# A change to a kernel

A Trainium2 kernel in Tile for eight cores. Each change is traced through the code before it is run; then its result is given, and at the end why.

## The inputs

From the reference program:

~~~python
kernel_name = 'mk_early_fusion_d1_tok_img512_r4_da41ed'
~~~

The reference program's inputs, by name, type and shape, before any split over the cores:

~~~text
x: bfloat16 [128, 3, 176, 208]
txt: bfloat16 [128, 32, 128]
L0_tok_W: bfloat16 [128, 768]
L0_tok_b: bfloat16 [128]
L0_tok_cls_token: bfloat16 [1, 1, 128]
L0_tok_pos_emb: bfloat16 [1, 144, 1]
L0_attn_We1: bfloat16 [128, 256]
L0_attn_be1: bfloat16 [256]
L0_attn_We2: bfloat16 [256, 128]
L0_attn_be2: bfloat16 [128]
L0_attn_Wk1: bfloat16 [128, 256]
L0_attn_bk1: bfloat16 [256]
L0_attn_Wk2: bfloat16 [256, 128]
L0_attn_bk2: bfloat16 [128]
L0_ffn_Wr: bfloat16 [128, 8]
L0_ffn_W1: bfloat16 [8, 128, 512]
L0_ffn_b1: bfloat16 [8, 512]
L0_ffn_W2: bfloat16 [8, 512, 128]
L0_ffn_b2: bfloat16 [8, 128]
~~~

## The kernel

This version passes the check below. Parts that the changes do not touch are left out, as marked.

~~~python
from concourse import mybir, bass
from concourse.libnrt import PhysicalAddress, logical_to_physical_core_id
from concourse.kernels.custom_comms.operand import remote_transfer, DstId, get_peer_info
BF = mybir.dt.bfloat16
F32 = mybir.dt.float32
FP = mybir.dt.float16
U32 = mybir.dt.uint32
ALU = mybir.AluOpType
ACTF = mybir.ActivationFunctionType
AX = mybir.AxisListType
GROUPS = [list(range(8))]
NB = 16
NP = 8
T = 176
H = 88
E = 8
# ... lines 17 to 30 stand in the diff
def kernel(tc, ins, outs):
    nc = tc.nc
    x, txt, out = ins["x"], ins["txt"], outs[0]
    W, bias, cls, pos = (ins["L0_tok_" + n] for n in ("W", "b", "cls_token", "pos_emb"))
    We1, be1, We2, be2, Wk1, bk1, Wk2, bk2 = (
        ins["L0_attn_" + n] for n in ("We1", "be1", "We2", "be2", "Wk1", "bk1", "Wk2", "bk2"))
    Wr, W1, b1, W2, b2 = (ins["L0_ffn_" + n] for n in ("Wr", "W1", "b1", "W2", "b2"))
    PSUM = bass.MemoryType.PSUM
    pid = nc.partition_id()
    mm = nc.tensor.matmul
    import contextlib
    es = contextlib.ExitStack()
    with es:
        cp = es.enter_context(tc.tile_pool(name="const", bufs=1))
        ctile = lambda name, shape, dt: cp.tile(shape, dt, name=name)
        h2 = [ctile(f"h2_{k}", [H, 4, 128], F32) for k in range(NP)]
        xn2 = [ctile(f"xn2_{k}", [H, 4, 128], FP) for k in range(NP)]
        epsc = ctile("epsc", [128, 1], F32)
        nc.vector.memset(epsc[:], 1e-5)
        nc.scalar.preload_act_table_set("natural_log_exp_and_others")
        identF = ctile("identF", [128, 128], F32)
# ... lines 52 to 54 left out
        identB = ctile("identB", [128, 128], BF)
        nc.vector.tensor_copy(out=identB[:], in_=identF[:])
        identH = ctile("identH", [128, 128], FP)
# ... lines 58 to 60 left out
        Wt = ctile("Wt", [96, 8, 128], BF)
# ... lines 62 to 74 left out
        ones = ctile("ones", [128, 128], BF)
# ... lines 76 to 78 left out
        aux = ctile("aux", [67, NP, 128], BF)
        nc.vector.memset(aux[64:67], 1.0)
        sel = ctile("sel", [67, 2, T], BF)
# ... lines 82 to 87 left out
        nc.gpsimd.affine_select(out=sel[64:66, :, 0:144], in_=sel[64:66, :, 0:144], pattern=[[0, 2], [-1, 144]],
                                compare_op=ALU.is_ge, fill=0.0, base=1000, channel_multiplier=-1000)
        def wload(name, shape, dt, src, q):
            t = ctile(name, shape, dt)
            q.dma_start(out=t[:], in_=src)
            return t
        fp_ = es.enter_context(tc.tile_pool(name="ffn", bufs=1))
        ftile = lambda name, shape, dt: fp_.tile(shape, dt, name=name)
        W1s = ctile("W1s", [128, E, 512], BF)
        W2s = ctile("W2s", [128, E, 4, 128], BF)
        b1b = ctile("b1b", [128, E, 4], BF)
        b2b = ctile("b2b", [E, 128], BF)
        b2s = ctile("b2s", [128, E], F32)
        pmm = es.enter_context(tc.tile_pool(name="pmm", bufs=7, space=PSUM))
# ... lines 102 to 110 stand in the diff
                t = xp.tile([96, 2, 2288], BF, name="X")
                for bb in range(2):
                    for c in range(3):
                        src = x[2 * k + bb, c].rearrange("(pw p1) w -> p1 pw w", p1=16)
                        nc.sync.dma_start(out=t[c * 16:c * 16 + 16, bb].rearrange("p (a w) -> p a w", w=208), in_=src)
                        if k == 0:
                            nc.scalar.dma_start(out=t[48 + c * 16:64 + c * 16, bb].rearrange("p (a w) -> p a w", w=208)[:, :, 0:200],
                                                in_=src[:, :, 8:208])
                if k == 0:
                    X[k] = t
                    return
                tf = t.rearrange("p b w -> p (b w)")
                nc.sync.dma_start(out=tf[48:96, 0:4568], in_=tf[0:48, 8:4576])
                X[k] = t
# ... lines 125 to 131 left out
            We1s = wload("We1s", [128, 256], BF, We1[:, :], nc.scalar)
            Wk1s = wload("Wk1s", [128, 256], BF, Wk1[:, :], nc.scalar)
            We2s = wload("We2s", [128, 2, 128], BF, We2.rearrange("(p c) d -> p c d", c=2), nc.scalar)
            Wk2s = wload("Wk2s", [128, 2, 128], BF, Wk2.rearrange("(p c) d -> p c d", c=2), nc.scalar)
# ... lines 136 to 140 left out
            bv = ctile("bv", [128, 5], F32)
# ... lines 142 to 144 left out
            be2s = ctile("be2s", [H, 128], F32)
            nc.vector.tensor_copy(out=be2s[:], in_=be2b[:])
            KQ = []
# ... lines 148 to 155 left out
            WrG = ctile("WrG", [128, 16, 128], BF)
            nc.gpsimd.memset(WrG[:], 0.0)
            WrGf = WrG.rearrange("p g m -> p (g m)")
            for e in range(E):
                n = 15 * 129 + 1
                nc.gpsimd.tensor_copy(out=WrGf[:, e * 16:e * 16 + n:129],
                                      in_=Wrs[:, e:e + 1].broadcast_to([128, 16]))
            wps = pmm.tile([96, 8, 128], BF, name="mm")
# ... lines 164 to 166 left out
            nc.scalar.activation(out=Wp[:, :, 1], in_=Wv[:, 1], func=ACTF.Copy)
            for j2 in range(8):
                nc.tensor.transpose(wps[:, j2], Wp[:, j2].rearrange("d s c p -> d (s c p)"), identB[:])
            nc.vector.tensor_copy(out=Wt[:], in_=wps[:])
            embs_bufs = []
            for i in range(NEMB):
                t = ctile(f"embs{i}", [H, 4, 129], FP)
# ... lines 174 to 328 stand in the diff
                nc.sync.dma_start(out=b1b[:], in_=b1.rearrange("e (p c) -> p e c", c=4))
                nc.sync.dma_start(out=b2b[:], in_=b2[:, :])
            cand = [{}, {}]
            def cand_load(half):
                cd = cand[half]
                cd["L"] = [ftile(f"L{half}{r}", [128, T], F32) for r in range(3)]
                cd["V"] = ftile(f"V{half}", [128, J + 1], F32)
                cd["I"] = ftile(f"I{half}", [128, J], U32)
                nc.vector.tensor_copy(out=cd["L"][0][:], in_=LG[half][:])
            def cand_round(half, r):
                cd = cand[half]
                vs, cur = cd["V"][:, 8 * r:8 * r + 8], cd["L"][r]
                nc.vector.max(out=vs, in_=cur[:])
                if r + 1 < J // 8:
                    nc.vector.match_replace(out=cd["L"][r + 1][:], in_to_replace=vs, in_values=cur[:], imm_value=-3.0e38)
            def cand_index(half, r):
                cd = cand[half]
                nc.vector.max_index(out=cd["I"][:, 8 * r:8 * r + 8], in_max=cd["V"][:, 8 * r:8 * r + 8], in_values=cd["L"][r][:])
            def cand_send(half):
                cd = cand[half]
                idxb = cd["idx"] = ftile(f"idxb{half}", [128, J], BF)
                nc.vector.tensor_copy(out=idxb[:], in_=cd["I"][:])
                scratch = nc.dram_tensor(f"idx_scratch{half}", [16, E, J], BF)
                nc.sync.dma_start(out=scratch.rearrange("g e j -> e g j"), in_=idxb[:])
                rep_ = cd["rep"] = ftile("idxrep", [H, 8, E * J], BF)
                nc.sync.dma_start(out=rep_.rearrange("p g n -> p (g n)"), in_=scratch[8 * half:8 * half + 8].rearrange("g e j -> (g e j)")
                                  .unsqueeze(0).broadcast_to([H, 8 * E * J]))
                cd["P"] = [ftile(f"P{sx}", [H, 8, E, J], BF) for sx in range(2)]
                cd["XE"] = ftile(f"XE{half}", [128, E, 8, J], FP)
            def cand_onehot(half, sx):
# ... lines 359 to 423 stand in the diff
        V = cand[1]["V"] = None
        b1s = ftile("b1s", [128, E * 4], F32)
        eul = ftile("eul", [128, J], F32)
        nc.gpsimd.memset(eul[:], 2.718281828459045)
        YT = [ftile(f"YT{h_}", [128, 8, E, J], BF) for h_ in range(2)]
        S = [ftile(f"S{c}", [H, 4, 256], BF) for c in range(4)]
        RV = ftile("RV", [128, J + 1], F32)
# ... lines 431 to 433 left out
        def ffn_in(half, e):
            Hs = hid_[half, e] = sp.tile([128, 4, 8 * J], BF, name="Hs")
            for c2 in range(2):
                hp = pmm.tile([128, 2, 8 * J], F32, name="mm")
# ... lines 438 to 443 left out
        def ffn_out(half, e):
            if e % 2 == 0:
                yps[half, e // 2] = pmm.tile([128, 2, 8, J], F32, name="mm")
# ... lines 447 to 455 left out
            tp = pmm.tile([96, 4, 2, 128], BF, name="mm")
# ... lines 457 to 463 left out
        def scatter(k):
            half, c, kk = k // 4, k // 2, k % 2
            sc = pmm.tile([H, 4, 128], F32, name="mm")
# ... lines 467 to 486 left out
            mrow = plg.tile([128, 3, 128], F32, name="LG")
# ... lines 488 to 501 left out
        def search(r, lo, fst):
            cmp_ = sp.tile([128, NT, J], BF, name="cmp")
# ... lines 504 to 508 left out
            cs = plg.tile([128, NT], F32, name="LG")
# ... lines 510 to 516 left out
            nlo = sp.tile([128, 1], F32, name="nlo")
            nc.vector.scalar_tensor_tensor(out=nlo[:], in0=cnt[:], scalar=fst[:, r, 0:1], in1=lo[:], op0=ALU.mult, op1=ALU.add)
            return nlo
        with tc.manual_schedule(engines={EN.PE, EN.Activation, EN.DVE}):
            cand_load(1)
            V = cand[1]["V"]
# ... lines 523 to 527 left out
            bt = plg.tile([128, E], BF, name="LG")
# ... lines 529 to 533 left out
            with tc.collective(replica_groups=GROUPS, shared_outs=[RV[:]], sems=1) as cc:
                inc = cc.remote_dma_broadcast_einops(RV[:], V[:], remote_sem=cc.sems[0],
# ... lines 536 to 558 left out
            zs = pmm.tile([128, 1], F32, name="mm")
# ... lines 560 to 598 left out
            wcp = plg.tile([96, 2, 16], F32, name="LG")
# ... lines 600 to 605 left out
            fp1 = plg.tile([128, 1], F32, name="LG")
# ... lines 607 to 610 left out
            scatter(0)
            scatter(1)
            FS = ftile("FS", [128, 1], F32)
            nc.vector.tensor_copy(out=FS[:], in_=fp1[:])
            weigh(0, 1)
            ffn_out(1, 1)
            ffn_in(1, 3)
# ... lines 618 to 634 stand in the diff
            ffn_out(1, 6)
            ffn_out(1, 7)
            ffn_evac(1, 3)
            weigh(1, 0)
            weigh(1, 1)
# ... lines 640 to 646 stand in the diff
                    inc = cc.remote_dma_broadcast_einops(RL[:], Lf[:], remote_sem=cc.sems[0],
                                                         rearrange="R (S b) t -> S (R b) t", sizes={"b": 16})
                    cc.wait_inc(cc.sems[0], inc, acquire=[RL[:]])
                mx = dp.tile([128, 2], F32, name="mx")
                nc.vector.tensor_reduce(out=mx[:, 0:1], in_=RL[:], axis=AX.X, op=ALU.max)
                nc.vector.tensor_reduce(out=mx[:, 1:2], in_=RL[:], axis=AX.X, op=ALU.min, negate=True)
                md = dp.tile([128, 2, 128], F32, name="md")
                nc.vector.tensor_tensor(out=md[:], in0=identF[:].unsqueeze(1).broadcast_to([128, 2, 128]),
                                        in1=mx[:].unsqueeze(2).broadcast_to([128, 2, 128]), op=ALU.mult)
                mr = pmm.tile([128, 2, 128], F32, name="mm")
                mm(mr[:], lhsT=onesF[:], rhs=md[:], start=True, stop=True)
                g_ = dp.tile([128, 2], F32, name="g_")
                nc.vector.reduce_max(out=g_[:], in_=mr[:], axis=AX.X)
                lo = dp.tile([128, 1], F32, name="lo")
                nc.vector.tensor_scalar(out=lo[:], in0=g_[:, 1:2], scalar1=-1.0, scalar2=None, op0=ALU.mult)
                rng = dp.tile([128, 1], F32, name="rng")
                nc.vector.tensor_tensor(out=rng[:], in0=g_[:, 0:1], in1=g_[:, 1:2], op=ALU.add)
                for r in range(6):
                    fs = d2.tile([128, NT], F32, name="fs")
                    nc.vector.tensor_scalar(out=fs[:], in0=frac[:, 0], scalar1=rng[:], scalar2=float(NT + 1) ** -r, op0=ALU.mult, op1=ALU.mult)
                    cmp_ = d2.tile([128, NT, T], BF, name="cmp")
                    nc.vector.scalar_tensor_tensor(out=cmp_[:], in0=RL[:].unsqueeze(1).broadcast_to([128, NT, T]), scalar=lo[:],
                                                   in1=fs[:].unsqueeze(2).broadcast_to([128, NT, T]), op0=ALU.subtract, op1=ALU.is_ge)
                    cn = d2.tile([128, NT], BF, name="cn")
                    with nc.allow_low_precision(reason="counts up to 176 are exact"):
                        nc.vector.tensor_reduce(out=cn[:], in_=cmp_[:], axis=AX.X, op=ALU.add)
                    cs = pmm.tile([128, NT], F32, name="mm")
                    mm(cs[:], lhsT=ones[:], rhs=cn[:], start=True, stop=True)
                    ge = d2.tile([128, NT], F32, name="ge")
                    cnt = d2.tile([128, 1], F32, name="cnt")
                    nc.vector.tensor_scalar(out=ge[:], in0=cs[:], scalar1=float(CAP) - 0.5, scalar2=0.0, op0=ALU.is_ge, op1=ALU.add,
                                            accum_out=cnt[:])
                    nlo = d2.tile([128, 1], F32, name="nlo")
                    nc.vector.scalar_tensor_tensor(out=nlo[:], in0=cnt[:], scalar=fs[:, 0:1], in1=lo[:], op0=ALU.mult, op1=ALU.add)
                    lo = nlo
                th = dp.tile([128, 1], F32, name="th")
                nc.vector.tensor_copy(out=th[:], in_=lo[:])
                TB = dp.tile([128, 1], F32, name="TB")
# ... lines 685 to 688 left out
                pe = dp.tile([128, T], F32, name="pe")
                nc.scalar.activation(out=pe[:], in_=Lf[:], func=ACTF.Exp, bias=nrm[:])
                ws = dp.tile([128, T], F32, name="ws")
                nc.vector.tensor_scalar(out=ws[:], in0=Lf[:], scalar1=TB[:], scalar2=RB[:, 0:1], op0=ALU.is_ge, op1=ALU.mult)
                nc.vector.tensor_tensor(out=ws[:], in0=ws[:], in1=pe[:], op=ALU.mult)
                wt = dp.tile([H, 2, E, 16], F32, name="wt")
                for sx in range(2):
                    wtp = pmm.tile([H, 128], F32, name="mm")
                    nc.tensor.transpose(wtp[:], ws[:, sx * H:(sx + 1) * H], identF[:])
                    nc.vector.tensor_copy(out=wt[:, sx].rearrange("p e g -> p (e g)"), in_=wtp[:])
                s8 = dp.tile([E, E, H], BF, name="s8")
                nc.vector.tensor_copy(out=s8[:], in_=identB[0:E, 0:E].unsqueeze(2).broadcast_to([E, E, H]))
                for k in range(NP):
                    xTp = pmm.tile([128, 4, H], FP, name="mm")
                    for i in range(4):
                        nc.tensor.transpose(xTp[:, i], xn2[k][:, i], identH[0:H, 0:H])
                    xT = d2.tile([128, 4, H], FP, name="xT")
                    nc.vector.tensor_copy(out=xT[:], in_=xTp[:])
                    acc = h2[k]
                    for e in range(E):
                        Hs = d2.tile([128, 4, 4, H], BF, name="Hd")
                        for c in range(4):
                            hp = pmm.tile([128, 4, H], F32, name="mm")
                            mm(hp[:], lhsT=W1s[:, e, c::4], rhs=xT[:], start=True, stop=True)
                            nc.scalar.activation(out=Hs[:, c], in_=hp[:], func=ACTF.Gelu, bias=b1s[:, 4 * e + c:4 * e + c + 1])
                        yp = pmm.tile([H, 4, 128], F32, name="mm")
# ... lines 715 to 718 left out
                        for i in range(4):
                            rho = 0 if i in (0, 3) else 1
                            sx = (0, 0, 1, 1)[i]
                            nc.vector.scalar_tensor_tensor(out=acc[:, i], in0=yp[:, i], scalar=wt[:, sx, e, 2 * k + rho:2 * k + rho + 1],
# ... lines 723 to 727 left out
        def emit(c):
            with tc.collective(replica_groups=GROUPS, shared_outs=[R[c][:]], sems=1, alternate_barrier_sems=True) as cc:
                for arm in tc.SwitchCoreId([EN.Pool, EN.SP], n=512):
                    me = arm.logical % 8
                    base = arm.logical - me
                    at = lambda r: PhysicalAddress.from_phys(logical_to_physical_core_id(base + r, arm.node_id_4), node_id=arm.node_id_4)
                    dst = at(0)
                    masks = [get_peer_info(at(r), dst).peer_dma_mask for r in range(8)]
                    if me:
                        cc.remote_dma_fused([remote_transfer(dst_ids=[DstId(rid=dst.rid, pnc=dst.pnc)], dma_engine_mask=masks[me],
                                                             remote_sem=cc.sems[0].sem, src=S[c][:], dst=R[c][:, me - 1])])
# ... lines 739 to 751 left out
        fp2 = plg.tile([128, 1], F32, name="LG")
# ... lines 753 to 758 left out
~~~

## The check

Each version is built for the chip and then run in the instruction-level simulator with its race detector on. The run must end, and the outputs must be finite and agree with the reference within bounds. A version can fail by a data race, a semaphore race, a deadlock, NaN or inf, wrong values, a read of memory that it has not written, or a refusal by the build. The simulator fills memory that was never written with NaN and refuses most reads of bytes that still belong to an earlier tile. Tile gives a tile its slot at its first write; tiles of one tag take their slots in the order in which the code first writes them, while other ready work may be reordered; a deadlock over slots is found when the kernel is built. The race detector takes semaphore waits and drains, with what follows from them, as order. Queue order serves between TensorE's matmuls and transposes, except in the row-tile case below; on another engine it does not order a compute instruction's write after an earlier compute instruction's read, whatever the distance. It also counts as data races, when nothing orders them, two engines on one PSUM bank and 32-partition quadrant, reads included; two matmuls from different row tiles of one tiling mode into one bank and quadrant; and two Pool instructions in which different Q7 cores both read or both write the same 16 partitions, the cores being counted from each operand's start partition. A wait on an engine's compute instruction covers its earlier compute instructions. Most reads of SBUF or PSUM bytes last written under another tensor's name are refused, padding included.

## Change 1, to the kernel above

~~~diff
--- before.py
+++ after.py
@@ -17,14 +17,72 @@
 J = 24
 NT = 15
 ROUNDS = 4
-NKQ = 3
+NW = 4
+NKQ = 4
 NEMB = 5
-ORDER = [16, 12, 0, 8, 13, 9, 5, 1, 14, 10, 6, 2, 15, 7, 11, 3, 4]
-SKEW = 4
 CAP = 1024
 def input_shard_spec():
     a = ("core_a", "core_b", "hbm")
     return {"x": (a, None, None, None), "txt": (a, None, None)}
+class Graph:
+    LAT = {"PE": 190, "ACT": 200, "DVE": 130, "POOL": 150, "NONE": 0}
+    def __init__(self, rings, psum, slots):
+        self.nodes, self.rings, self.psum, self.slots = [], rings, psum, slots
+        self.free = {e: 0.0 for e in self.LAT}
+        self.ring = [None] * slots
+        self.head = 0
+    def add(self, prio, opts, reads, writes, fn, after=0.0):
+        self.nodes.append(dict(prio=(prio, len(self.nodes)), opts=opts, reads=reads, writes=writes, fn=fn, after=after))
+    def run(self, slack=60):
+        writers, readers = {}, {}
+        for n in self.nodes:
+            for t in n["writes"]:
+                writers.setdefault(t, []).append(n)
+            for t in n["reads"]:
+                readers.setdefault(t, []).append(n)
+        for n in self.nodes:
+            d = []
+            for t in n["reads"]:
+                d += writers.get(t, [])
+            for t in n["writes"]:
+                base, k = t
+                if base in self.rings:
+                    old = (base, k - self.rings[base])
+                    d += readers.get(old, []) + writers.get(old, [])
+            n["deps"] = [m for m in d if m is not n]
+        todo, started = list(self.nodes), set()
+        while todo:
+            best = []
+            for n in todo:
+                if any("end" not in m for m in n["deps"]):
+                    continue
+                ready = max([n["after"]] + [m["end"] + (self.LAT[m["eng"]] if m["eng"] != "PE" or n["opts"][0][0] != "PE" else 0) for m in n["deps"]])
+                need = [t for t in n["writes"] if t[0] in self.psum and t not in started]
+                ok = True
+                for i, t in enumerate(need):
+                    old = self.ring[(self.head + i) % self.slots]
+                    if old is not None:
+                        rd = readers.get(old, []) + writers.get(old, [])
+                        if any("end" not in m for m in rd):
+                            ok = False
+                            break
+                        ready = max([ready] + [m["end"] + self.LAT[m["eng"]] for m in rd])
+                if not ok:
+                    continue
+                fin, st, eng = min((max(ready, self.free[e]) + c, max(ready, self.free[e]), e) for e, c in n["opts"])
+                best.append((st, n["prio"], fin, eng, n, need))
+            m0 = min(b[0] for b in best)
+            st, _, fin, eng, n, need = min((b for b in best if b[0] <= m0 + slack), key=lambda b: b[1])
+            for t in need:
+                started.add(t)
+                self.ring[self.head] = t
+                self.head = (self.head + 1) % self.slots
+            n["end"], n["eng"] = fin, eng
+            if eng != "NONE":
+                self.free[eng] = fin
+            todo.remove(n)
+            n["fn"](eng)
+        return max(self.free.values())
 def row_tiles(g):
     k, rho = divmod(g, 2)
     return (4 * k, 4 * k + 3) if rho == 0 else (4 * k + 1, 4 * k + 2)
@@ -102,9 +160,7 @@
         plg = es.enter_context(tc.tile_pool(name="plg", bufs=1, space=PSUM))
         ab = contextlib.ExitStack()
         with ab:
-            wp = ab.enter_context(tc.tile_pool(name="wp", bufs=2))
-            w3 = ab.enter_context(tc.tile_pool(name="w3", bufs=3))
-            w5 = ab.enter_context(tc.tile_pool(name="w5", bufs=4))
+            w5 = ab.enter_context(tc.tile_pool(name="w5", bufs=NW))
             xp = ab.enter_context(tc.tile_pool(name="xp", bufs=3))
             X = {}
             def load_x(k):
@@ -174,155 +230,176 @@
                 nc.vector.memset(t[:, :, 128:129], 1.0)
                 embs_bufs.append(t)
             LG = {}
-            def rstd_of(mv):
-                ln = w5.tile([H, 4], F32, name="ln")
-                nc.scalar.activation(out=ln[:], in_=mv[:, :, 1], func=ACTF.Ln, bias=epsc[0:H])
-                rs = w5.tile([H, 4], F32, name="rs")
-                nc.scalar.activation(out=rs[:], in_=ln[:], func=ACTF.Exp, scale=-0.5)
-                nm = w5.tile([H, 4], F32, name="nm")
-                nc.vector.scalar_tensor_tensor(out=nm[:], in0=mv[:, :, 0], scalar=-1.0, in1=rs[:], op0=ALU.mult, op1=ALU.mult)
-                return rs, nm
+            TS = {}
+            ENG = {"ACT": nc.scalar, "DVE": nc.vector, "POOL": nc.gpsimd}
+            rings = {n: NW for n in ("hTs", "hb", "xn", "xT", "hk", "he", "hb2", "AT0", "AT1", "dg0", "dg1", "x2T", "st", "mv", "ln", "rs", "nm",
+                                     "st2", "mv2", "ln2", "rs2", "nm2", "mx0", "mx1")}
+            rings.update({"KQ": NKQ, "em": NEMB})
+            G = Graph(rings, {"hT", "h", "xTp", "pk0", "pk1", "pe0", "pe1", "kp", "ep", "sc0", "sc1", "sT0", "sT1", "ot0", "ot1", "x2p", "gp", "qp"}, 7)
+            def tl(pool, k, name, shape, dt):
+                if (k, name) not in TS:
+                    TS[k, name] = pool.tile(shape, dt, name="mm" if pool is pmm else name)
+                return TS[k, name]
+            def scaled(eng, o, i, rs, nm):
+                if eng == "ACT":
+                    nc.scalar.activation(out=o, in_=i, func=ACTF.Identity, scale=rs, bias=nm)
+                else:
+                    ENG[eng].tensor_scalar(out=o, in0=i, scalar1=rs, scalar2=nm, op0=ALU.mult, op1=ALU.add)
+            def copy(eng, o, i):
+                if eng == "ACT":
+                    nc.scalar.activation(out=o, in_=i, func=ACTF.Copy)
+                else:
+                    ENG[eng].tensor_copy(out=o, in_=i)
+            def norm(k, sfx, src, srcname, dst, dstname):
+                T4 = lambda n, w: tl(w5, k, n + sfx, [H, 4, w] if w > 1 else [H, 4], F32)
+                def stats(eng, i0):
+                    for i in range(i0, i0 + 2):
+                        nc.vector.bn_stats(out=T4("st", 6)[:, i], in_=src()[:, i])
+                    for i in range(i0, i0 + 2):
+                        nc.vector.bn_aggr(out=T4("mv", 2)[:, i], in_=T4("st", 6)[:, i])
+                for i0 in (0, 2):
+                    G.add(k, [("DVE", 620)], [(srcname, k)], [("st" + sfx, k), ("mv" + sfx, k)], lambda e, i0=i0: stats(e, i0))
+                G.add(k, [("ACT", 190)], [("mv" + sfx, k)], [("ln" + sfx, k)],
+                      lambda e: nc.scalar.activation(out=T4("ln", 1)[:], in_=T4("mv", 2)[:, :, 1], func=ACTF.Ln, bias=epsc[0:H]))
+                G.add(k, [("ACT", 100)], [("ln" + sfx, k)], [("rs" + sfx, k)],
+                      lambda e: nc.scalar.activation(out=T4("rs", 1)[:], in_=T4("ln", 1)[:], func=ACTF.Exp, scale=-0.5))
+                G.add(k, [("DVE", 70)], [("mv" + sfx, k), ("rs" + sfx, k)], [("nm" + sfx, k)],
+                      lambda e: nc.vector.scalar_tensor_tensor(out=T4("nm", 1)[:], in0=T4("mv", 2)[:, :, 0], scalar=-1.0, in1=T4("rs", 1)[:],
+                                                               op0=ALU.mult, op1=ALU.mult))
+                for i in range(4):
+                    G.add(k, [("POOL", 421), ("DVE", 260), ("ACT", 290)], [(srcname, k), ("rs" + sfx, k), ("nm" + sfx, k)], [(dstname, k)],
+                          lambda e, i=i: scaled(e, dst()[:, i], src()[:, i], T4("rs", 1)[:, i:i + 1], T4("nm", 1)[:, i:i + 1]))
             def pair(k):
-                if k + 2 < NP:
-                    load_x(k + 2)
-                Xk = X.pop(k)
-                hT = pmm.tile([128, 2, T], F32, name="mm")
-                mm(hT[:], lhsT=aux[:, k], rhs=sel[:], start=True, stop=False)
-                Xv = Xk.rearrange("p b (n s) -> p b n s", s=16)
-                for j2 in range(8):
-                    mm(hT[:, :, 1:144], lhsT=Wt[:, j2], rhs=Xv[:, :, :, j2], start=False, stop=(j2 == 7))
-                hTs = wp.tile([128, 2, 2, H], F32, name="hTs")
-                nc.scalar.activation(out=hTs.rearrange("p b j t -> p b t j"), in_=hT.rearrange("p b (t j) -> p b t j", j=2), func=ACTF.Copy)
-                yield
-                h = pmm.tile([H, 4, 128], F32, name="mm")
-                for i in range(4):
-                    nc.tensor.transpose(h[:, i], hTs[:, i // 2, i % 2], identF[:])
-                hb = w5.tile([H, 4, 128], F32, name="hb")
-                nc.scalar.activation(out=hb[:], in_=h[:], func=ACTF.Copy)
-                yield
-                st = w5.tile([H, 4, 6], F32, name="st")
-                mv = w5.tile([H, 4, 2], F32, name="mv")
-                for i in range(4):
-                    nc.vector.bn_stats(out=st[:, i], in_=hb[:, i])
-                for i in range(4):
-                    nc.vector.bn_aggr(out=mv[:, i], in_=st[:, i])
-                yield
-                rs, nm = rstd_of(mv)
-                yield
-                xn = wp.tile([H, 4, 128], FP, name="xn")
-                for i in range(4):
-                    (nc.vector if i == 0 else nc.gpsimd).tensor_scalar(out=xn[:, i], in0=hb[:, i], scalar1=rs[:, i:i + 1],
-                                                                       scalar2=nm[:, i:i + 1], op0=ALU.mult, op1=ALU.add)
-                yield
-                xTp = pmm.tile([128, 4, H], FP, name="mm")
-                for i in range(4):
-                    nc.tensor.transpose(xTp[:, i], xn[:, i], identH[0:H, 0:H])
-                xT = wp.tile([128, 4, H], FP, name="xT")
-                nc.scalar.activation(out=xT[:], in_=xTp[:], func=ACTF.Copy)
-                yield
-                hid = {}
+                P = lambda n, shape, dt=F32: tl(pmm, k, n, shape, dt)
+                B = lambda n, shape, dt: tl(w5, k, n, shape, dt)
+                add = lambda *a, **kw: G.add(k, *a, **kw)
+                hT = lambda: P("hT", [128, 2, T])
+                hTs = lambda: B("hTs", [128, 2, 2, H], F32)
+                def tok(e):
+                    if k + 2 < NP:
+                        load_x(k + 2)
+                    if k == 5:
+                        load_ffn()
+                    Xk = X.pop(k)
+                    mm(hT()[:], lhsT=aux[:, k], rhs=sel[:], start=True, stop=False)
+                    Xv = Xk.rearrange("p b (n s) -> p b n s", s=16)
+                    for j2 in range(8):
+                        mm(hT()[:, :, 1:144], lhsT=Wt[:, j2], rhs=Xv[:, :, :, j2], start=False, stop=(j2 == 7))
+                add([("PE", 1370)], [], [("hT", k)], tok, after=4600.0 * k)
+                add([("ACT", 344), ("DVE", 440)], [("hT", k)], [("hTs", k)],
+                    lambda e: copy(e, hTs().rearrange("p b j t -> p b t j"), hT().rearrange("p b (t j) -> p b t j", j=2)))
+                h = lambda: P("h", [H, 4, 128])
+                hb = lambda: B("hb", [H, 4, 128], F32)
+                def htr(e):
+                    for i in range(4):
+                        nc.tensor.transpose(h()[:, i], hTs()[:, i // 2, i % 2], identF[:])
+                add([("PE", 540)], [("hTs", k)], [("h", k)], htr)
+                add([("ACT", 478), ("DVE", 600)], [("h", k)], [("hb", k)], lambda e: copy(e, hb()[:], h()[:]))
+                xn = lambda: B("xn", [H, 4, 128], FP)
+                norm(k, "", hb, "hb", xn, "xn")
+                xTp = lambda: P("xTp", [128, 4, H], FP)
+                xT = lambda: B("xT", [128, 4, H], FP)
+                def xtr(e):
+                    for i in range(4):
+                        nc.tensor.transpose(xTp()[:, i], xn()[:, i], identH[0:H, 0:H])
+                add([("PE", 190)], [("xn", k)], [("xTp", k)], xtr)
+                add([("ACT", 344), ("DVE", 440)], [("xTp", k)], [("xT", k)], lambda e: copy(e, xT()[:], xTp()[:]))
                 def mlp1(nm_, w, col):
-                    hs = w3.tile([128, 2, 4, H], FP, name="hid" + nm_)
-                    hid[nm_] = hs
-                    for c in range(2):
-                        hp = pmm.tile([128, 4, H], F32, name="mm")
-                        mm(hp[:], lhsT=w[:, c::2], rhs=xT[:], start=True, stop=True)
-                        if nm_ == "k" and c == 0:
-                            nc.vector.tensor_scalar(out=hs[:, c], in0=hp[:], scalar1=bv[:, col + c:col + c + 1], scalar2=0.0,
+                    hs = lambda: B("h" + nm_, [128, 2, 4, H], FP)
+                    def act(e, c):
+                        hp = P(f"p{nm_}{c}", [128, 4, H])
+                        if e == "DVE":
+                            nc.vector.tensor_scalar(out=hs()[:, c], in0=hp[:], scalar1=bv[:, col + c:col + c + 1], scalar2=0.0,
                                                     op0=ALU.add, op1=ALU.max)
                         else:
-                            nc.scalar.activation(out=hs[:, c], in_=hp[:], func=ACTF.Relu, bias=bv[:, col + c:col + c + 1])
-                mlp1("k", Wk1s, 2)
-                hb2 = w3.tile([H, 4, 128], F32, name="hb2")
-                nc.gpsimd.tensor_tensor(out=hb2[:], in0=hb[:], in1=be2s[:].unsqueeze(1).broadcast_to([H, 4, 128]), op=ALU.add)
-                yield
-                mlp1("e", We1s, 0)
-                kp = pmm.tile([128, 4, H], F32, name="mm")
-                for c in range(2):
-                    mm(kp[:], lhsT=Wk2s[:, c], rhs=hid["k"][:, c], start=(c == 0), stop=(c == 1))
+                            nc.scalar.activation(out=hs()[:, c], in_=hp[:], func=ACTF.Relu, bias=bv[:, col + c:col + c + 1])
+                    for c in range(2):
+                        add([("PE", 184)], [("xT", k)], [(f"p{nm_}{c}", k)],
+                            lambda e, c=c: mm(P(f"p{nm_}{c}", [128, 4, H])[:], lhsT=w[:, c::2], rhs=xT()[:], start=True, stop=True))
+                        add([("ACT", 438), ("DVE", 492)], [(f"p{nm_}{c}", k)], [("h" + nm_, k)], lambda e, c=c: act(e, c))
+                    return hs
+                hk = mlp1("k", Wk1s, 2)
                 Ks, Qs = KQ[k % NKQ]
-                nc.vector.tensor_scalar(out=Ks[0:64], in0=kp[0:64], scalar1=bv[0:64, 4:5], scalar2=None, op0=ALU.add)
-                nc.scalar.activation(out=Qs[0:64], in_=kp[64:128], func=ACTF.Identity, bias=bv[64:128, 4:5])
-                yield
-                ep = pmm.tile([H, 4, 128], F32, name="mm")
-                for i in range(4):
+                kp = lambda: P("kp", [128, 4, H])
+                def kpm(e):
                     for c in range(2):
-                        mm(ep[:, i], lhsT=hid["e"][:, c, i], rhs=We2s[:, c], start=(c == 0), stop=(c == 1))
+                        mm(kp()[:], lhsT=Wk2s[:, c], rhs=hk()[:, c], start=(c == 0), stop=(c == 1))
+                def biased(e, o, i, b):
+                    if e == "DVE":
+                        nc.vector.tensor_scalar(out=o, in0=i, scalar1=b, scalar2=None, op0=ALU.add)
+                    else:
+                        nc.scalar.activation(out=o, in_=i, func=ACTF.Identity, bias=b)
+                add([("PE", 368)], [("hk", k)], [("kp", k)], kpm)
+                add([("DVE", 492), ("ACT", 438)], [("kp", k)], [("KQ", k)], lambda e: biased(e, Ks[0:64], kp()[0:64], bv[0:64, 4:5]))
+                add([("ACT", 438)], [("kp", k)], [("KQ", k)], lambda e: biased(e, Qs[0:64], kp()[64:128], bv[64:128, 4:5]))
+                he = mlp1("e", We1s, 0)
+                hb2 = lambda: B("hb2", [H, 4, 128], F32)
+                ep = lambda: P("ep", [H, 4, 128])
                 em = embs_bufs[k % NEMB]
-                nc.scalar.activation(out=em[:, :, 0:128], in_=ep[:], func=ACTF.Copy)
-                scs = []
-                for bb in range(2):
-                    sc = pmm.tile([H, 2, T], F32, name="mm")
-                    scs.append(sc)
+                def epm(e):
+                    for i in range(4):
+                        for c in range(2):
+                            mm(ep()[:, i], lhsT=he()[:, c, i], rhs=We2s[:, c], start=(c == 0), stop=(c == 1))
+                sc = [lambda bb=bb: P(f"sc{bb}", [H, 2, T]) for bb in range(2)]
+                mx = [lambda bb=bb: B(f"mx{bb}", [H, 2], F32) for bb in range(2)]
+                dg = [lambda bb=bb: B(f"dg{bb}", [H, 2, H], BF) for bb in range(2)]
+                sT = [lambda bb=bb: P(f"sT{bb}", [H, 2, T]) for bb in range(2)]
+                AT = [lambda bb=bb: B(f"AT{bb}", [H, 2, T], FP) for bb in range(2)]
+                ot = [lambda bb=bb: P(f"ot{bb}", [H, 2, 129]) for bb in range(2)]
+                def scm(e, bb):
                     for jq in range(2):
-                        mm(sc[:, jq], lhsT=Qs[:, 2 * bb + jq], rhs=Ks[:, 2 * bb:2 * bb + 2], start=True, stop=True)
-                dgs, mxs = [], []
-                for bb in range(2):
-                    mx = w5.tile([H, 2], F32, name=f"mx{bb}")
-                    nc.vector.reduce_max(out=mx[:], in_=scs[bb][:], axis=AX.X)
-                    mxs.append(mx)
-                yield
-                for bb in range(2):
-                    mx = mxs[bb]
-                    dg = wp.tile([H, 2, H], BF, name=f"dg{bb}")
-                    dgs.append(dg)
+                        mm(sc[bb]()[:, jq], lhsT=Qs[:, 2 * bb + jq], rhs=Ks[:, 2 * bb:2 * bb + 2], start=True, stop=True)
+                def dgm(e, bb):
                     for jq in range(2):
-                        nc.gpsimd.tensor_scalar(out=dg[:, jq], in0=identB[0:H, 0:H], scalar1=mx[:, jq:jq + 1], scalar2=-1.0,
-                                                op0=ALU.mult, op1=ALU.mult)
-                yield
-                ATs = []
-                for bb in range(2):
-                    sT = pmm.tile([H, 2, T], F32, name="mm")
+                        ENG[e].tensor_scalar(out=dg[bb]()[:, jq], in0=identB[0:H, 0:H], scalar1=mx[bb]()[:, jq:jq + 1], scalar2=-1.0,
+                                             op0=ALU.mult, op1=ALU.mult)
+                def sTm(e, bb):
                     for jk in range(2):
-                        mm(sT[:, jk], lhsT=Ks[:, 2 * bb + jk], rhs=Qs[:, 2 * bb:2 * bb + 2], start=True, stop=False)
-                        mm(sT[:, jk], lhsT=ones[0:H, 0:H], rhs=dgs[bb][:], start=False, stop=True)
-                    AT = wp.tile([H, 2, T], FP, name=f"AT{bb}")
-                    nc.scalar.activation(out=AT[:], in_=sT[:], func=ACTF.Exp)
-                    ATs.append(AT)
-                yield
-                for bb in range(2):
-                    AT = ATs[bb]
-                    ot = pmm.tile([H, 2, 129], F32, name="mm")
+                        mm(sT[bb]()[:, jk], lhsT=Ks[:, 2 * bb + jk], rhs=Qs[:, 2 * bb:2 * bb + 2], start=True, stop=False)
+                        mm(sT[bb]()[:, jk], lhsT=ones[0:H, 0:H], rhs=dg[bb]()[:], start=False, stop=True)
+                def otm(e, bb):
                     for jq in range(2):
                         for jk in range(2):
-                            mm(ot[:, jq], lhsT=AT[:, jk, jq * H:(jq + 1) * H], rhs=em[:, 2 * bb + jk], start=(jk == 0), stop=(jk == 1))
+                            mm(ot[bb]()[:, jq], lhsT=AT[bb]()[:, jk, jq * H:(jq + 1) * H], rhs=em[:, 2 * bb + jk], start=(jk == 0), stop=(jk == 1))
+                def res(e, bb):
                     rc = w5.tile([H, 2], F32, name=f"rc{bb}")
-                    nc.vector.reciprocal(out=rc[:], in_=ot[:, :, 128])
+                    nc.vector.reciprocal(out=rc[:], in_=ot[bb]()[:, :, 128])
                     for jq in range(2):
-                        nc.vector.scalar_tensor_tensor(out=h2[k][:, 2 * bb + jq], in0=ot[:, jq, 0:128], scalar=rc[:, jq:jq + 1],
-                                                       in1=hb2[:, 2 * bb + jq], op0=ALU.mult, op1=ALU.add)
-                yield
-                st = w5.tile([H, 4, 6], F32, name="st2")
-                mv = w5.tile([H, 4, 2], F32, name="mv2")
-                for i in range(4):
-                    nc.vector.bn_stats(out=st[:, i], in_=h2[k][:, i])
-                for i in range(4):
-                    nc.vector.bn_aggr(out=mv[:, i], in_=st[:, i])
-                yield
-                rs, nm = rstd_of(mv)
-                yield
-                for i in range(4):
-                    if i >= 2:
-                        nc.gpsimd.tensor_scalar(out=xn2[k][:, i], in0=h2[k][:, i], scalar1=rs[:, i:i + 1], scalar2=nm[:, i:i + 1],
-                                                op0=ALU.mult, op1=ALU.add)
-                    else:
-                        nc.vector.tensor_scalar(out=xn2[k][:, i], in0=h2[k][:, i], scalar1=mv[:, i, 0:1], scalar2=rs[:, i:i + 1],
-                                                op0=ALU.subtract, op1=ALU.mult)
-                yield
-                x2p = pmm.tile([128, 4, H], FP, name="mm")
-                for i in range(4):
-                    nc.tensor.transpose(x2p[:, i], xn2[k][:, i], identH[0:H, 0:H])
-                x2T = wp.tile([128, 4, H], FP, name="x2T")
-                nc.scalar.activation(out=x2T[:], in_=x2p[:], func=ACTF.Copy)
-                yield
-                if k % 4 == 0:
-                    LG[k // 4] = plg.tile([128, T], F32, name="LG")
-                if k == 4:
-                    mm(LG[1][:], lhsT=identF[:], rhs=cand[0]["L"][0][:], start=True, stop=False)
-                for rho in range(2):
-                    g = 2 * k + rho
-                    rhs = x2T[:, 0:4:3] if rho == 0 else x2T[:, 1:3]
-                    mm(LG[k // 4][:], lhsT=WrG[:, g], rhs=rhs, start=(g == 0), stop=(g % 8 == 7))
+                        nc.vector.scalar_tensor_tensor(out=h2[k][:, 2 * bb + jq], in0=ot[bb]()[:, jq, 0:128], scalar=rc[:, jq:jq + 1],
+                                                       in1=hb2()[:, 2 * bb + jq], op0=ALU.mult, op1=ALU.add)
+                for bb in range(2):
+                    add([("PE", 186)], [("KQ", k)], [(f"sc{bb}", k)], lambda e, bb=bb: scm(e, bb))
+                    add([("DVE", 431)], [(f"sc{bb}", k)], [(f"mx{bb}", k)], lambda e, bb=bb: nc.vector.reduce_max(out=mx[bb]()[:], in_=sc[bb]()[:], axis=AX.X))
+                    add([("POOL", 610), ("DVE", 280)], [(f"mx{bb}", k)], [(f"dg{bb}", k)], lambda e, bb=bb: dgm(e, bb))
+                add([("PE", 550)], [("he", k)], [("ep", k)], epm)
+                add([("ACT", 478), ("DVE", 600)], [("ep", k)], [("em", k)], lambda e: copy(e, em[:, :, 0:128], ep()[:]))
+                add([("POOL", 1217), ("DVE", 600)], [("hb", k)], [("hb2", k)],
+                    lambda e: ENG[e].tensor_tensor(out=hb2()[:], in0=hb()[:], in1=be2s[:].unsqueeze(1).broadcast_to([H, 4, 128]), op=ALU.add))
+                for bb in range(2):
+                    add([("PE", 372)], [("KQ", k), (f"dg{bb}", k)], [(f"sT{bb}", k)], lambda e, bb=bb: sTm(e, bb))
+                    add([("ACT", 344)], [(f"sT{bb}", k)], [(f"AT{bb}", k)],
+                        lambda e, bb=bb: nc.scalar.activation(out=AT[bb]()[:], in_=sT[bb]()[:], func=ACTF.Exp))
+                for bb in range(2):
+                    add([("PE", 276)], [(f"AT{bb}", k), ("em", k)], [(f"ot{bb}", k)], lambda e, bb=bb: otm(e, bb))
+                    add([("DVE", 740)], [(f"ot{bb}", k), ("hb2", k)], [("h2", k)], lambda e, bb=bb: res(e, bb))
+                norm(k, "2", lambda: h2[k], "h2", lambda: xn2[k], "xn2")
+                x2p = lambda: P("x2p", [128, 4, H], FP)
+                x2T = lambda: B("x2T", [128, 4, H], FP)
+                def x2tr(e):
+                    for i in range(4):
+                        nc.tensor.transpose(x2p()[:, i], xn2[k][:, i], identH[0:H, 0:H])
+                add([("PE", 190)], [("xn2", k)], [("x2p", k)], x2tr)
+                add([("ACT", 344), ("DVE", 440)], [("x2p", k)], [("x2T", k)], lambda e: copy(e, x2T()[:], x2p()[:]))
+                def lg(e):
+                    if k % 4 == 0:
+                        LG[k // 4] = plg.tile([128, T], F32, name="LG")
+                    if k == 4:
+                        mm(LG[1][:], lhsT=identF[:], rhs=cand[0]["L"][0][:], start=True, stop=False)
+                    for rho in range(2):
+                        g = 2 * k + rho
+                        rhs = x2T()[:, 0:4:3] if rho == 0 else x2T()[:, 1:3]
+                        mm(LG[k // 4][:], lhsT=WrG[:, g], rhs=rhs, start=(g == 0), stop=(g % 8 == 7))
+                add([("PE", 190)], [("x2T", k)] + ([("L", 0)] if k == 4 else [("LG", k - 1)] if k % 4 else []), [("LG", k)], lg)
             def load_ffn():
                 nc.sync.dma_start(out=W1s[:], in_=W1.rearrange("e d f -> d e f"))
                 nc.sync.dma_start(out=W2s[:], in_=W2.rearrange("e (p c) d -> p e c d", c=4))
@@ -359,65 +436,54 @@
                 cd = cand[half]
                 nc.vector.tensor_scalar(out=cd["P"][sx].rearrange("p g e j -> p (g e j)"), in0=cd["rep"].rearrange("p g n -> p (g n)"),
                                         scalar1=pcol[0:H, sx:sx + 1], scalar2=None, op0=ALU.is_equal)
-            def cand_gather(half, g2):
+            gps, qps = {}, {}
+            def cand_gather_mm(half, g2):
                 cd = cand[half]
-                gp = pmm.tile([128, 2, E, J], F32, name="mm")
+                gp = gps[half, g2] = pmm.tile([128, 2, E, J], F32, name="mm")
                 for gg in range(2):
                     g = half * 8 + 2 * g2 + gg
                     for sx, i in enumerate(row_tiles(g)):
                         mm(gp[:, gg], lhsT=xn2[i // 4][:, i % 4], rhs=cd["P"][sx][:, 2 * g2 + gg], start=(sx == 0), stop=(sx == 1))
-                o = cd["XE"][:, :, 2 * g2:2 * g2 + 2].rearrange("p e g j -> p g e j")
-                if g2 % 2:
-                    nc.scalar.activation(out=o, in_=gp[:], func=ACTF.Copy)
-                else:
-                    nc.vector.tensor_copy(out=o, in_=gp[:])
+            def cand_gather_ev(half, g2, eng):
+                copy(eng, cand[half]["XE"][:, :, 2 * g2:2 * g2 + 2].rearrange("p e g j -> p g e j"), gps[half, g2][:])
+            def cand_gather(half, g2):
+                cand_gather_mm(half, g2)
+                cand_gather_ev(half, g2, "ACT" if g2 % 2 else "DVE")
             Q = [ftile(f"Q{h_}", [96, 2, 8, 2, H], BF) for h_ in range(2)]
-            def scatter_onehot(half, g2, eng):
-                qp = pmm.tile([96, 2, 2, 2, H], BF, name="mm")
+            def scatter_onehot_mm(half, g2):
+                qp = qps[half, g2] = pmm.tile([96, 2, 2, 2, H], BF, name="mm")
                 for gg in range(2):
                     for q in range(2):
                         for sx in range(2):
                             nc.tensor.transpose(qp[:, q, gg, sx], cand[half]["P"][sx][:, 2 * g2 + gg, 4 * q:4 * q + 4].rearrange("p e j -> p (e j)"),
                                                 identB[0:H, 0:H])
-                o = Q[half][:, :, 2 * g2:2 * g2 + 2]
-                if eng == "act":
-                    nc.scalar.activation(out=o, in_=qp[:], func=ACTF.Copy)
-                else:
-                    nc.vector.tensor_copy(out=o, in_=qp[:])
+            def scatter_onehot_ev(half, g2, eng):
+                copy(eng, Q[half][:, :, 2 * g2:2 * g2 + 2], qps[half, g2][:])
+            def scatter_onehot(half, g2, eng):
+                scatter_onehot_mm(half, g2)
+                scatter_onehot_ev(half, g2, eng)
             def candidates_a():
-                cand_load(0)
+                add = lambda *a, **kw: G.add(100, *a, **kw)
+                add([("DVE", 200)], [("LG", i) for i in range(4)], [("L", 0)], lambda e: cand_load(0))
                 for r in range(3):
-                    cand_round(0, r)
-                    cand_index(0, r)
-                    if r < 2:
-                        yield
-                cand_send(0)
-                for _ in range(6):
-                    yield
+                    add([("DVE", 510)], [("L", 0)] + [("V", i) for i in range(r)], [("V", r)], lambda e, r=r: cand_round(0, r))
+                    add([("DVE", 252)], [("V", r)], [("I", r)], lambda e, r=r: cand_index(0, r))
+                add([("DVE", 80)], [("I", r) for r in range(3)], [("idx", 0)], lambda e: cand_send(0))
+                add([("NONE", 5000)], [("idx", 0)], [("rep", 0)], lambda e: None)
                 for sx in range(2):
-                    cand_onehot(0, sx)
-                    yield
+                    add([("DVE", 529)], [("rep", 0)], [("P", sx)], lambda e, sx=sx: cand_onehot(0, sx))
                 for g2 in range(4):
-                    cand_gather(0, g2)
-                    scatter_onehot(0, g2, "act")
-                    yield
-            live = []
-            tick, started = 0, 0
+                    add([("PE", 340)], [("P", 0), ("P", 1)] + [("xn2", g2)], [("gp", g2)], lambda e, g2=g2: cand_gather_mm(0, g2))
+                    add([("ACT", 371), ("DVE", 465)], [("gp", g2)], [("XE", g2)], lambda e, g2=g2: cand_gather_ev(0, g2, e))
+                for g2 in range(4):
+                    add([("PE", 400)], [("P", 0), ("P", 1)], [("qp", g2)], lambda e, g2=g2: scatter_onehot_mm(0, g2))
+                    add([("ACT", 600), ("DVE", 431)], [("qp", g2)], [("Q", g2)], lambda e, g2=g2: scatter_onehot_ev(0, g2, e))
             EN = mybir.EngineType
             with tc.manual_schedule(engines={EN.PE, EN.Activation, EN.DVE, EN.Pool}):
-                while live or started < NP:
-                    if started < NP and tick % SKEW == 0:
-                        live.append([pair(started), 0])
-                        started += 1
-                        if started == 6:
-                            load_ffn()
-                    if tick == 3 * SKEW + 17:
-                        live.append([candidates_a(), 100])
-                    for one in sorted(live, key=lambda o: ORDER.index(o[1]) if o[1] < 100 else o[1]):
-                        one[1] += 1
-                        if next(one[0], "end") == "end":
-                            live.remove(one)
-                    tick += 1
+                for k in range(NP):
+                    pair(k)
+                candidates_a()
+                G.run()
         sp = es.enter_context(tc.tile_pool(name="sp", bufs=2))
         of = out.rearrange("(r b) (t two) d -> t r b (two d)", two=2, r=8)
         rp = es.enter_context(tc.tile_pool(name="rp", bufs=1))
@@ -618,17 +684,17 @@
             scatter(2)
             scatter(3)
             ffn_evac(1, 0)
-            scatter_onehot(1, 0, "dve")
+            scatter_onehot(1, 0, "DVE")
             ffn_out(1, 2)
             ffn_in(1, 4)
-            scatter_onehot(1, 1, "dve")
+            scatter_onehot(1, 1, "DVE")
             ffn_out(1, 3)
             ffn_in(1, 5)
             ffn_evac(1, 1)
-            scatter_onehot(1, 2, "dve")
+            scatter_onehot(1, 2, "DVE")
             ffn_out(1, 4)
             ffn_in(1, 6)
-            scatter_onehot(1, 3, "dve")
+            scatter_onehot(1, 3, "DVE")
             ffn_out(1, 5)
             ffn_in(1, 7)
             ffn_evac(1, 2)
@@ -640,7 +706,7 @@
             for k in range(4, 8):
                 scatter(k)
         def dense():
-            with tc.tile_pool(name="dn", bufs=1) as dp, tc.tile_pool(name="dn2", bufs=2) as d2:
+            with tc.tile_pool(name="dn", bufs=1) as dp, tc.tile_pool(name="dn2", bufs=1) as d2:
                 Lf = cand[1]["L"][0]
                 RL = dp.tile([128, T], F32, name="RL")
                 with tc.collective(replica_groups=GROUPS, shared_outs=[RL[:]], sems=1) as cc:
~~~

### Trace

1. The diff, hunk by hunk.
- Constants: `NKQ` 3 to 4, new `NW = 4`, `ORDER` and `SKEW` removed; class `Graph`, a build-time list scheduler that picks issue order and engine.
- Pools `wp` (2 bufs) and `w3` (3 bufs) removed; their tags move to `w5` with `bufs=NW`.
- `pair(k)` becomes graph nodes; `rstd_of` becomes `norm` with suffixed tags; `load_ffn()` moves into `tok` at k = 5; engine choices among ACT, DVE, POOL.
- `cand_gather` and `scatter_onehot` split into matmul and evacuation halves; `candidates_a` becomes nodes; the tick loop becomes `G.run()`.
- Engine strings "dve" to "DVE".
- In `dense()`, pool `dn2` goes from `bufs=2` to `bufs=1`: tags `fs`, `cmp`, `cn`, `ge`, `cnt`, `nlo`, `xT`, `Hd`.

2. The `dn2` hunk, run by hand. The search loop ends each trip with
`nlo = d2.tile([128, 1], F32, name="nlo")`,
`scalar_tensor_tensor(out=nlo[:], in0=cnt[:], scalar=fs[:, 0:1], in1=lo[:], ...)`, `lo = nlo`.
- r = 0: `lo` is `dp.tile(name="lo")`. The tile nlo#0 takes the only slot of tag `nlo`.
- r = 1: `lo` is nlo#0. It is read by the `cmp_` instruction (`scalar=lo[:]`) and by the last instruction (`in1=lo[:]`), which is also the first write of nlo#1.
- With two slots nlo#1 took slot 1, nlo#2 took slot 0 after nlo#0's last reader in r = 1, and so on to r = 5 in slot 1.

Does nlo#1 get a slot with one buffer? It receives the slot at its first write. The slot is free only once nlo#0 is released, and the release depends on all accessors of nlo#0. One accessor is the very instruction that writes nlo#1. That instruction needs a release that needs its own completion. No schedule breaks this cycle, and r = 2 to 5 repeat it.

3. The other `dn2` tags at one slot. `fs` of trip r is last read by the `nlo` instruction of trip r, and the next `fs` is written by a different instruction that reads only `frac` and `rng`; it simply follows. `cmp`, `cn` and `cnt` are each consumed inside their trip, and `ge` is written there and never read. `xT` of pair k is read by all 8 × 4 matmuls before pair k+1's copy, and `Hd` of expert e is read by the `yp` matmuls before expert e+1's Gelu. These serialise without a cycle; only `nlo` feeds its successor in one instruction.

4. Is `dense()` traced? The call is in lines that are left out (723 to 758 region). The printed lines define it with a collective and output path as the fallback, and the diff edits its pool in the same change that grows `w5`. The printed body, whenever traced, holds the cycle of step 2, and a slot deadlock is found at build regardless of which runtime branch is taken.

5. SBUF growth, which would be met earlier as a refusal. Bytes per partition per buffer: `hTs` 1408, `xn` 1024, `xT` 704, `dg0`/`dg1` 352 each, `AT0`/`AT1` 704 each, `x2T` 704: 5952, from 2 to 4 buffers adds 11904. `hk`, `he` 1408 each and `hb2` 2048: 4864, from 3 to 4 adds 4864. New tags `ln2`, `rs2`, `nm2` are 16 B each before padding. One more `KQ` pair has its shape in left-out lines 148 to 155. Growth is about 17 KiB in the `ab` scope, plus `KQ`. `dn2` sheds roughly 5280 (`cmp`) + 2816 (`Hd`) + 704 (`xT`) bytes. The total cannot be formed, since several tiles are not printed, so an overflow stays possible but unshown.

6. PSUM ring in `Graph.run`. All `pmm` tiles use tag "mm" with 7 slots. A node needing a new tile checks `self.ring[(self.head + i) % self.slots]` and is held until all readers and writers of that old tile have "end", meaning they were already emitted. So when PSUM tile n is first written, tile n−7 has all accessors earlier in program order and at most 6 others are live. `gp` and `qp` are in the `psum` set and allocate in their matmul node. `wps` is evacuated before the graph. No slot cycle arises from the emitted order.

7. Could `best` be empty at build, so that `min` fails? That needs the head slot's reader to depend on a new PSUM tile. Readers of PSUM tiles are evacuations, `hTs`, `hb`, `mx`, `AT` and `res` among them. Ring dependencies couple them: the copy `hT`→`hTs` of pair k needs `htr` of pair k−4 (a PSUM node), and `res` needs only `ot` and `hb2`. `tok` has no dependencies but `after=4600.0 * k`, so pair k starts long after pair k−4's early stages. The `hb` copy of pair k needs `hb2` of k−4, which needs `res` of k−8, absent. The `KQ` write of pair k needs `sT` of k−4 while holding `kp`; at a lag of 4 × 4600 that is near or past done, and lower k has priority. A stall is unlikely, though not excluded by a single line.

8. SBUF rings against pool slots. `rings` gives each `w5` name depth 4, equal to `bufs=NW`; a writer of pair k is emitted after readers and writers of pair k−4. `rc0`/`rc1` are allocated, written and read inside `res`. `KQ[k % NKQ]` and `embs_bufs[k % NEMB]` have rings 4 and 5, so data of pair k−4 or k−5 is read before being overwritten. `xp` has 3 slots: `tok(k)` issues `load_x(k + 2)` while X[k], X[k+1] are live, and X[k−1]'s matmuls were emitted in `tok(k−1)`, provided the `tok` nodes come in k order, which `after` and priority give.

9. The single `plg` slot. `LG[1]` is allocated at k = 4, whose node reads `("L", 0)`, written by `cand_load(0)` after all four `("LG", i)` writers. k = 5 to 7 chain on `("LG", k - 1)`. The matmul flags are unchanged: `start=(g == 0)`, and the identity matmul starts group 1. The seed reads `cand[0]["L"][0]`, which `cand_round` only reads. That closes.

10. Operand legality. POOL appears in `scaled`, `dgm` and the `hb2` add, all SBUF; the Trainium skill, "PSUM — Partial Sum Buffer", bars GpSimd from PSUM, and every PSUM evacuation offers only ACT or DVE. `kp[0:64]` and `kp[64:128]` are different quadrants. The `Qs` write from partitions 64 to 127 stays on ACT as before. `xn2` for i < 2 now computes x·rs + nm instead of (x − mean)·rs, equal up to rounding. `cand_gather_mm(0, g2)` uses g = 2·g2 + gg, so `row_tiles` gives i // 4 = g2, matching its read of `("xn2", g2)`. `copy` with "DVE" indexes `ENG["DVE"]` correctly in the later calls.

11. Weighing. The `nlo` self-cycle at `bufs=1` is certain on every schedule once `dense()` is traced and is found at build as a slot deadlock at trip r = 1. An SBUF overflow (step 5) or an empty `best` (step 7) would come earlier but is only possible. The forecast is a deadlock over the `nlo` slot.

Verdict before the run: it deadlocks (chance of passing: 5 in 100).

### Result

The version deadlocked.

~~~text
concourse.bass_interp.DeadlockException: Deadlock detected!
Tile fs_6711 (needed by I-6712, InstTensorScalarPtr from kernel.py::732) is waiting for a slot of tag 'fs' (without tag= or offset=, a tile's tag is its name) of pool 'dn2' (bufs=1); all of that tag's slots are held by fs_6698.
Tile nlo_6709 (needed by I-6710, InstTensorScalarPtr from kernel.py::746) is waiting for a slot of tag 'nlo' (without tag= or offset=, a tile's tag is its name) of pool 'dn2' (bufs=1); all of that tag's slots are held by nlo_6696.
If the tiles on a line above must be live at the same time, raise bufs= for their tag or give some of them another tag.
Core 0, ins I-6714, InstTensorScalarPtr from kernel.py::734 deadlocked waiting for instruction I-6710, InstTensorScalarPtr from kernel.py::746 to complete in instruction I-6714
Core 0, ins I-6714, InstTensorScalarPtr from kernel.py::734 deadlocked waiting for instruction I-6712, InstTensorScalarPtr from kernel.py::732 to complete in instruction I-6714
Core 0, ins I-6716, InstTensorReduce from kernel.py::738 deadlocked waiting for instruction I-6714, InstTensorScalarPtr from kernel.py::734 to complete in instruction I-6716
Core 0, ins I-6718, InstMatmult from kernel.py::740 deadlocked waiting for instruction I-6716, InstTensorReduce from kernel.py::738 to complete in instruction I-6718
Core 0, ins I-6721, InstTensorScalarPtr from kernel.py::743 deadlocked waiting for instruction I-6718, InstMatmult from kernel.py::740 to complete in instruction I-6721
Core 0, ins I-6723, InstTensorScalarPtr from kernel.py::746 deadlocked waiting for instruction I-6721, InstTensorScalarPtr from kernel.py::743 to complete in instruction I-6723
Core 0, ins I-6723, InstTensorScalarPtr from kernel.py::746 deadlocked waiting for instruction I-6712, InstTensorScalarPtr from kernel.py::732 to complete in instruction I-6723
[cut]
~~~

## Trying a fix

Step 2 found it: I-6710 at line 746 needs the slot that nlo_6696 holds while, by that step, reading nlo_6696 as `lo`. The fs line follows: fs_6698 waits for I-6710 to read it, so fs_6711 waits. The other printed core 0 waits descend from these before the cut. Only `nlo` needs two live tiles.

~~~diff
--- before.py
+++ after.py
@@ -743,5 +743,5 @@
                     nc.vector.tensor_scalar(out=ge[:], in0=cs[:], scalar1=float(CAP) - 0.5, scalar2=0.0, op0=ALU.is_ge, op1=ALU.add,
                                             accum_out=cnt[:])
-                    nlo = d2.tile([128, 1], F32, name="nlo")
+                    nlo = d2.tile([128, 1], F32, name=f"nlo{r % 2}")
                     nc.vector.scalar_tensor_tensor(out=nlo[:], in0=cnt[:], scalar=fs[:, 0:1], in1=lo[:], op0=ALU.mult, op1=ALU.add)
                     lo = nlo
~~~

Alternate trips write tags nlo0 and nlo1. A tag returns two trips later, when its previous tile was last read in the trip between, so the cycle ends and `fs` is freed each trip. The large tags keep one buffer; the cost is one tiny slot. The residual risk is a second fault in the left-out dense lines or a race in the graph phase, which the build-time deadlock kept from running. A pass is the likelier result. Chance of passing: 84 in 100.

The patched version passed the check.

The run confirms that a second `nlo` slot closes the deadlock; the patched version was not run on a chip. The patch cures the fault: the value carried between trips and the new one now sit under different tags. `dn2` keeps `bufs=1`, so the change stands, and what it gives up is one small slot. The search loop's `fs`, `cmp`, `cn`, `ge` and `cnt` manage with one slot each.

## Why change 1 failed

The rule comes from the check's description and the trace: a tile takes its slot at its first write, and a slot is free again only after its holder's last access. One instruction therefore cannot read a tile and first write the next tile of the same one-slot tag. Before the change, `bufs=2` on `dn2` let the old and the new `nlo` be live together.

On a chip. The build stops while the instructions are being ordered, so no program exists and nothing reaches a chip.

The trace in hindsight. Step 2 decided it, and holds.

Step 4 rested on left-out lines for the call of `dense()`; the message shows that it was traced. Step 5 lacked the `KQ` shape and a total, and steps 7 and 8 leaned on the timing of `after=4600.0 * k`. The patched version settles these doubts: it passes with the same `Graph`, `NW = 4` and `NKQ = 4`, so neither an overflow nor an empty `best` occurs. Step 3 holds that `fs` makes no cycle of its own; the message lists it because the blocked `nlo` instruction has still to read `fs_6698`.

To carry over. When a pool is cut to `bufs=1`, check each of its tags for a loop-carried tile such as `lo = nlo`, where the instruction that first writes the next tile of a tag, or one that comes after it, reads the previous tile. Where that reader is the writing instruction itself, or one that depends on it, the two tiles need two slots, under one tag or under two.
